# A change to a kernel

A Trainium2 kernel in raw Bass. Each change is traced through the code before it is run; then its result is given, and at the end why.

## The inputs

The reference program's inputs, by name, type and shape:

~~~text
L0_attn_hidden_states: float32 [4, 256, 512]
L0_attn_Wqkv: float32 [512, 544]
L0_attn_Wo: float32 [512, 512]
L0_ffn_router_w: float32 [512, 16]
L0_ffn_router_b: float32 [16]
L0_ffn_router_bias: float32 [16]
L0_ffn_ew1: float32 [16, 512, 128]
L0_ffn_eb1: float32 [16, 128]
L0_ffn_ew2: float32 [16, 512, 128]
L0_ffn_eb2: float32 [16, 128]
L0_ffn_ew3: float32 [16, 128, 512]
L0_ffn_eb3: float32 [16, 512]
L0_ffn_sw1: float32 [512, 256]
L0_ffn_sb1: float32 [256]
L0_ffn_sw2: float32 [512, 256]
L0_ffn_sb2: float32 [256]
L0_ffn_sw3: float32 [256, 512]
L0_ffn_sb3: float32 [512]
~~~

## The kernel

This version passes the check below. Parts that the changes do not touch are left out, as marked.

~~~python
from contextlib import ExitStack
import numpy as np
import concourse.bass as bass
from concourse import mybir
from concourse.alu_op_type import AluOpType as ALU
F32 = mybir.dt.float32
BF16 = mybir.dt.bfloat16
I32 = mybir.dt.int32
U32 = mybir.dt.uint32
ACT = mybir.ActivationFunctionType
AX_X = mybir.AxisListType.X
ds = bass.ds
P = 128
BATCH, SEQ, DIM = 4, 256, 512
TOKENS = BATCH * SEQ
NT = TOKENS // P
KC = DIM // P
E, GROUPS, INTER = 16, 4, 128
# ... lines 19 to 23 left out
EG = 4
# ... lines 25 to 27 left out
LAST = LEAD
# ... lines 29 to 32 left out
HEADS, HD = 32, 16
QT = SEQ // P
# ... lines 35 to 41 left out
R_REST = SPREAD * HD
# ... lines 43 to 58 left out
def shape_constants():
# ... lines 60 to 75 left out
    pos = np.arange(SEQ, dtype=np.float64)
    rows_q = np.concatenate([
        np.broadcast_to(bf16_parts(slopes)[:, :, None], (3, HEADS, SEQ)),
        bf16_parts(-slopes[:, None] * pos[None, :])])
    at = np.arange(SEQ)
    steps = [(t, n) for t in range(QT) for n in range(1, STEPS + 1)]
    step_q = np.stack([np.where((at // P == t) & (at % P // STEP < n), NEG, 0.0) for t, n in steps])
    step_k = np.stack([(at // P == t) & (at % P // STEP == n) for t, n in steps])
    rows_q = np.concatenate([rows_q, np.broadcast_to(step_q[:, None, :], (len(steps), HEADS, SEQ))]).astype(np.float32)
    rows_k = np.concatenate([np.tile(pos, (3, 1)), np.ones((3, SEQ)), step_k, np.ones((3, SEQ))])
    rows_k = np.repeat(rows_k[:, None, :], BATCH, 1).astype(np.float32)
    return {"const_f": const_f, "const_b": const_b, "rows_q": np.ascontiguousarray(rows_q), "rows_k": rows_k}
def build(nc, x_in, wqkv_in, wo_in, rw_in, rb_in, rbias_in, ew1, eb1, ew2, eb2, ew3, eb3,
          sw1, sb1, sw2, sb2, sw3, sb3, const_f, const_b, rows_q, rows_k, out):
    with ExitStack() as ctx:
        def sb(name, shape, dt=F32):
            return ctx.enter_context(nc.sbuf_tensor(name, shape, dt))
        sems = {}
        def sem(name):
            if name not in sems:
                sems[name] = ctx.enter_context(nc.semaphore(name))
            return sems[name]
        xn_dram = nc.dram_tensor("xn_dram", (TOKENS, DIM), F32).ap()
# ... lines 99 to 104 stand in the diff
        w3 = sb("w3", [P, E, DIM])
        turns = sb("turns", [P, KC * (DIM + 2 * HD)])
        sw12 = turns[:, 0:KC * 2 * SHARED].rearrange("p (c f) -> p c f", c=KC)
        wkv = turns[:, KC * 2 * SHARED:].rearrange("p (c f) -> p c f", c=KC)
        turns2 = sb("turns2", [P, KC * DIM])
        sw3s = turns2[:, 0:SHARED // P * DIM].rearrange("p (c d) -> p c d", d=DIM)
        wo = turns2[:].rearrange("p (c d) -> p c d", d=DIM)
        xg_first = turns2[:, SHARED // P * DIM:].rearrange("p (c d) -> p c d", d=DIM)
        rw = sb("rw", [P, KC, 2 * E])
        cf = sb("cf", [P, C_END])
        cb = sb("cb", [P, B_END], BF16)
        eb = sb("eb", [E, 2 * INTER])
        wj = sb("wj", [P, 2, KC, 2 * INTER])
        wq = wj[:].rearrange("p a c f -> p (a c f)").rearrange("p (c f) -> p c f", c=KC)
        shb = sb("shb", [P, 2, SHARED // P])
        e3x = sb("e3x", [GROWS, DIM], BF16)
        rbc = sb("rbc", [P, 2, E])
        neghalf = sb("neghalf", [P, NT])
        mark = sb("mark", [P, 1 + E // EG])
# ... lines 124 to 135 left out
        arena = sb("arena", [P, WORDS])
        used = {"ffn": 0, "att": 0}
        def view(kind, shape, dt=F32, at=None):
            n = int(np.prod(shape[1:]))
            words = n if dt != BF16 else (n + 1) // 2
            if at is None:
                at = used[kind]
                used[kind] += words
                assert used[kind] <= WORDS, (kind, used[kind])
            v = arena[0:shape[0], at:at + words]
            if dt != F32:
                v = v.bitcast(dt)
            if len(shape) == 2:
                return v
            names = "abcd"[:len(shape) - 1]
            return v.rearrange(f"p ({' '.join(names)}) -> p {' '.join(names)}",
                               **{c: s for c, s in zip(names, shape[1:])})
        xn = view("ffn", [P, NT, DIM])
        yg = view("ffn", [P, NT, CHOICES, DIM], at=0)
# ... lines 155 to 161 left out
        early = used["ffn"]
# ... lines 163 to 165 left out
        xg_at = used["ffn"]
        xg = view("ffn", [P, 2, DIM])
        xgT = view("ffn", [P, 2, KC, P])
        onehot_p = view("ffn", [P, CHOICES * NT, P], BF16, at=xg_at)
        onehot_j = view("ffn", [P, CHOICES * NT, 2, JP], BF16, at=xg_at + CHOICES * NT * P // 2)
        jcmp = view("ffn", [E, JP, E], at=xg_at + CHOICES * NT * P // 2 + CHOICES * NT * JP)
# ... lines 172 to 187 left out
        gate = view("ffn", [P, NT, E])
        grest = view("ffn", [P, NT, E])
        gparts = view("ffn", [P, NT, GROWS], BF16)
        cnt = view("ffn", [P, 4, E])
        cnti = view("ffn", [P, E], I32)
        slot = view("ffn", [P, CHOICES, NT])
        sloti = view("ffn", [P, CHOICES, NT], I32)
        sji = view("ffn", [P, 2, CHOICES * NT], I32)
        sjf = view("ffn", [P, 2, CHOICES * NT])
        listf = view("ffn", [P, JP])
        jexf = view("ffn", [E, JP])
        of_job = view("ffn", [E, JP])
        ebj = view("ffn", [P, 2, JP])
        jex = view("ffn", [1, JP], I32)
        jm = view("ffn", [1, 1], I32)
        later = view("ffn", [1, E // EG - 1])
# ... lines 204 to 209 stand in the diff
        nm = view("att", [P, QT, HEADS])
# ... lines 211 to 222 stand in the diff
        rb = view("att", [P, 2, SEQ], at=pr_at + KC * SEQ)
        qp = view("att", [P, 3, KC, SEQ], BF16, at=pr_at + 2 * 3 * 2 * P)
        def pr_blocks(par, pair):
            return pr[:, par, pair, :].rearrange("p (n h q) -> p n h q", n=3, h=2)
        ps = ctx.enter_context(nc.psum_tensor("ps", [P, 8, 512], F32))
        PS_GU, PS_HT, PS_Y, PS_XT, PS_MISC = 0, 2, 3, 5, 7
        ps_logit = ps[:, PS_MISC, 0:256].rearrange("p (c j e) -> p j c e", c=2, j=NT // 2)[:, :, :, 0:E]
        ps_rank = ps[:, PS_MISC, 256:384].rearrange("p (t e) -> p t e", e=E)
        ps_count = ps[:, PS_MISC, 384:384 + E]
        ps_list = ps[:, PS_MISC, 416:416 + 2 * JP]
        PS_ST, PS_S, PS_O, PS_A = 0, 4, 6, 7
        def z_bank(t):
            return PS_HT if t == 7 else PS_Y + t % 2
        def bc(ap, shape):
            return ap.to_broadcast(shape)
# ... lines 238 to 240 left out
        LN = ((range(0, NT // 2), range(NT // 2, NT)), tuple(range(QT * b, QT * (b + 1)) for b in range(BATCH)))
        ITEMS = (0, 1, None, 2, 3)
        K_RUNS = ((0, 3), (3, 2), (5, 1))
        FIRST_COUNTS = ((1, 2),) * 8 + ((2, 2),) * 2
        def first_heads(b, n):
            i = len(ITEMS) * (b - 2) + n
            at = sum(c for counts in FIRST_COUNTS[:i] for c in counts)
            half = at + FIRST_COUNTS[i][0]
            return range(at, half), range(half, half + FIRST_COUNTS[i][1])
# ... lines 250 to 253 left out
        def at_bank(b, t):
            return PS_S + 1 - t if b + 2 == BATCH else PS_O if b + 1 == BATCH and t == 1 else PS_A
        Q_INS = (16 * (len(QPART) + 1), 16 * len(QPART))
        def experts_in(eng, e, part):
            w = (ew1, ew2)[part]
            eng.dma_start(w12[:, e:e + EG, :, part * INTER:(part + 1) * INTER].rearrange("p e c f -> p (e c) f"),
                          w[e:e + EG].rearrange("e (c p) f -> p (e c) f", p=P)).then_inc(sem(f"ew_in{e // EG}"), 16)
        def k_rows(eng, b):
            eng.dma_start(kT[0:R_REST, b], k_dram[b].rearrange("d r t -> (d r) t")).then_inc(sem(f"q_in{b % 2}0"), 16)
        def ffn_sp(f):
            for t in range(NT):
                nc.sync.wait_ge(sem("xn"), NT * f + t + 1)
                nc.sync.dma_start(xn_dram[t * P:(t + 1) * P, :], xn[:, t, :]).then_inc(sem("xn_out"), 16)
            if f == 1:
                nc.sync.wait_ge(sem("a_wo"), NT)
# ... lines 269 to 277 stand in the diff
                    nc.sync.dma_start(w3[:, e:e + EG, :], ew3[e:e + EG].rearrange("e p d -> p e d")).then_inc(sem(f"ew_in{e // EG}"), 16)
            if f == 0:
                nc.sync.dma_start(wkv, wqkv_in[:, DIM:].rearrange("(c p) n -> p c n", p=P)).then_inc(sem("wqkv_in"), 16)
            nc.sync.wait_ge(sem("jex"), f + 1)
            rest = nc.sync.value_load(jm[:], min_val=JOBS_LEAST // 2 - AHEAD, max_val=JOBS // 2 - AHEAD)
            outs = nc.sync.to_reg(16 * rest + 32)
            nc.sync.wait_ge(sem(f"y_out{f}_1"), outs)
            nc.sync.wait_ge(sem(f"y_out{f}_0"), outs)
            nc.sync.wait_ge(sem("y_end"), 16 * (f + 1))
            def y_rows(tiles):
                for t in tiles:
                    nc.sync.dma_start(yg[:, t], y_dram.rearrange("(c n) d -> n c d", c=CHOICES)[t * P:(t + 1) * P]).then_inc(sem(f"yg{t}"), 16)
            y_rows(range(4))
            if f == 0:
                nc.sync.dma_start(wq, wqkv_in[:, 0:DIM].rearrange("(c p) n -> p c n", p=P)).then_inc(sem("wqkv_in"), 16)
# ... lines 293 to 298 left out
        def att_sp():
            sp = nc.sync
            def outs(b, items=range(len(ITEMS))):
                for n in items:
                    c = ITEMS[n]
                    sp.wait_ge(sem("parts"), len(ITEMS) * b + n + 1)
                    if c is None:
                        for at, count in K_RUNS:
                            sp.dma_start(k_dram[b, :, at:at + count], kp[:, 0:count]).then_inc(sem("k_out"), 16)
                    else:
                        sp.dma_start(q_dram[b, :, c * P:(c + 1) * P, :].rearrange("k p t -> p k t"), qp[:, :, c, :]).then_inc(sem(f"q_out{c}"), 16)
            def q_rows(b, first, last):
                p = b % 2
                for c in range(first // 8, last // 8):
                    sp.wait_ge(sem(f"q_out{c}"), 16 * (b + 1))
                if b >= 2:
                    sp.wait_ge(sem("st_done"), HEADS // 2 * (b - 2) + last // 2)
                for r in range(len(QPART)):
                    sp.dma_start(qside[r:R_REST:SPREAD, p, first:last],
                                 q_dram[b, QPART[r], first * HD:last * HD].rearrange("(h d) t -> d h t", d=HD)
                                 ).then_inc(sem(f"q_in{p}{0 if first == 0 else 1}"), 16)
                if first == 0:
                    sp.wait_ge(sem("k_out"), 16 * len(K_RUNS) * (b + 1))
                    k_rows(sp, b)
            def m_rows(b, half):
                p = b % 2
                heads = slice(half * HEADS // 2, (half + 1) * HEADS // 2)
                rows = [slice(q * HEADS + heads.start, q * HEADS + heads.stop) for q in range(QT)]
                sp.wait_ge(sem("m_parts"), 2 * b + half + 1)
                for q in range(QT):
                    sp.dma_start(m_dram[p, :, rows[q], :].rearrange("k r q -> r k q"), mp[rows[q]]).then_inc(sem("m_out"), 16)
                sp.wait_ge(sem("m_out"), 32 * (2 * b + half + 1))
                for q in range(QT):
                    sp.dma_start(qside[R_MAX:ROWS, p, heads, q * P:(q + 1) * P], m_dram[p, :, rows[q], :]).then_inc(sem(f"m_in{half}"), 16)
            outs(0, (0, 1, 2))
            sp.wait_ge(sem("comb"), NT // 2)
            q_rows(0, 0, HEADS // 2)
            outs(0, (3, 4))
            outs(1, (0, 1))
            q_rows(0, HEADS // 2, HEADS)
            outs(1, (2, 3, 4))
            sp.wait_ge(sem("comb"), NT)
            q_rows(1, 0, HEADS)
            outs(2)
            m_rows(0, 0)
# ... lines 344 to 359 stand in the diff
                odd_in(4 * b + 1)
                if b + 1 < BATCH:
                    m_rows(b + 1, 0)
                sums_of_even(4 * b + 2)
                odd_in(4 * b + 2)
                sums_of_even(4 * b + 3)
                if b + 2 < BATCH:
                    q_rows(b + 2, HEADS // 2, HEADS)
                odd_in(4 * b + 3)
                if b + 1 < BATCH:
                    m_rows(b + 1, 1)
        @block.sync
        def _(sp):
            for n in range(0, NT, 2):
                sp.dma_start(x[:, n:n + 2, :], x_in[n * P:(n + 2) * P, :].rearrange("(t p) d -> p t d", p=P)).then_inc(sem(f"x_in{n // 2}"), 16)
            sp.wait_ge(sem("pool_set"), 1)
            sp.dma_start(rw[:, :, 0:E], rw_in.rearrange("(c p) e -> p c e", p=P)).then_inc(sem("small_in"), 16)
            sp.dma_start(rbc[:, 0, :], rb_in.partition_broadcast(P)).then_inc(sem("small_in"), 16)
            sp.dma_start(rbc[:, 1, :], rbias_in.partition_broadcast(P)).then_inc(sem("small_in"), 16)
            sp.dma_start(shb[:, 0, :], sb1.rearrange("(c p) -> p c", p=P), allow_slow_non_contiguous=True).then_inc(sem("shb_in"), 16)
            sp.dma_start(shb[:, 1, :], sb2.rearrange("(c p) -> p c", p=P), allow_slow_non_contiguous=True).then_inc(sem("shb_in"), 16)
            for n in range(len(EPART)):
                sp.dma_start(e3f[n * E:(n + 1) * E, :], eb3).then_inc(sem("e3_in"), 16)
            sp.dma_start(e3f[len(EPART) * E:, :], sb3.partition_broadcast(len(EPART))).then_inc(sem("e3_in"), 16)
            sp.dma_start(eb[:, 0:INTER], eb1).then_inc(sem("bias_in"), 16)
            sp.dma_start(eb[:, INTER:], eb2).then_inc(sem("bias_in"), 16)
            experts_in(sp, 0, 1)
# ... lines 387 to 389 left out
            for t in range(NT):
                sp.wait_ge(sem("comb"), NT + t + 1)
                sp.dma_start(out[t * P:(t + 1) * P, :], x[:, t, :]).then_inc(sem("stored"), 16)
            sp.wait_ge(sem("stored"), 16 * NT)
        def bias_parts():
# ... lines 395 to 402 left out
            for n in range(2):
                link(pool.tensor_copy(e3x[:], e3f))
                link(pool.tensor_scalar(e3t, e3x[:], cf[0:GROWS, C_PART + n:C_PART + n + 1], None, ALU.mult))
# ... lines 406 to 423 left out
        def ln_rstd(f, n):
            nc.gpsimd.wait_ge(sem("var"), 2 * f + n + 1)
            at = slice(LN[f][n][0], LN[f][n][-1] + 1)
            nc.gpsimd.tensor_tensor(rstd[:, at], varE[:, at], neghalf[:, at], ALU.pow).then_inc(sem("rstd"), 1)
        def ffn_pool(f):
# ... lines 429 to 444 left out
            def scatter(rows, buf, done):
                pool.indirect_dma_start(y_dram, bass.IndirectOffsetOnAxis(ap=rows, axis=0), ysb[:, buf, :], None,
# ... lines 447 to 460 left out
            last = [pool.to_reg(2 * rest + k + 1) for k in range(LAST)]
            for k, done in enumerate(last):
                pool.wait_ge(sem("rowl"), f + 1)
                pool.wait_ge(sem(f"y_sb{f}"), done)
                par = k % 2
                if k == LAST - 1:
                    scatter(rowl[:, k:k + 1], 2, "y_end")
                else:
                    scatter(rowl[:, k:k + 1], par, f"y_out{f}_{par}")
# ... lines 470 to 472 left out
        def att_pool():
            pool = nc.gpsimd
            def parts(b, n):
                c, i = ITEMS[n], len(ITEMS) * b + n
                r, low = (rb[:, i % 2], qp[:, :, c, :]) if c is not None else (rb[0:HD, i % 2], kp)
# ... lines 478 to 515 left out
        def _(pool):
# ... lines 517 to 519 left out
            for g in range(1, E // EG):
# ... lines 521 to 527 left out
        def xnT_copy(f, t):
# ... lines 529 to 531 left out
            nc.scalar.copy(xnT[:, t].rearrange("p c q -> p (c q)"), ps[:, xn_bank(f, t), :]).then_inc(sem("xnT"), 1)
        def ffn_act(f):
# ... lines 534 to 547 left out
            act.copy(lgT[:], ps[:, PS_XT, 0:2 * P]).then_inc(sem("lgT"), 1)
            act.wait_ge(sem("lg"), f + 1)
            act.activation(t16[:].rearrange("p t e -> p (t e)"), lg[:].rearrange("p t e -> p (t e)"), ACT.Exp).then_inc(sem("rexp"), 1)
            def shared(first, last):
                for t in range(first, last):
                    if t == 4 + f:
                        for n in range(2):
                            act.wait_ge(sem("gt"), 2 * f + n + 1)
                            act.copy(gateT[:, 4 * n:4 * n + 4, :].rearrange("e t q -> e (t q)"), ps[0:GROWS, PS_XT + n, :]).then_inc(sem("gateT"), 1)
# ... lines 557 to 564 left out
            if f == 0:
                act.wait_ge(sem("need"), 1)
                counts = [act.value_load(need[0:1, g - 1:g], min_val=1, max_val=49) for g in range(1, E // EG)]
            shared(FIRST - 1, FIRST)
            if f == 0:
                act.wait_ge(sem("ew_in0"), 48)
                for g in range(1, E // EG):
                    act.wait_ge(sem(f"ew_in{g}"), counts[g - 1])
            def gather_copy(j, par):
                act.wait_ge(sem(f"xgt{f}"), j + 1)
                act.copy(xgT[:, par].rearrange("p c q -> p (c q)"), ps[:, PS_XT + par, :]).then_inc(sem(f"xgT{f}"), 1)
            def silu(j, par):
                act.wait_ge(sem(f"gu{f}"), j + 1)
                act.activation(sg[:, par, 0:INTER], ps[:, PS_GU + par, 0:P], ACT.Silu, bias=ebj[:, 0, ds(j, 1)]).then_inc(sem(f"silu{f}"), 1)
            def weights_copy(j, par, e):
                if not (type(j) is int and j < 2):
                    act.wait_ge(sem(f"gu{f}"), j - 1)
                act.copy(wj[:, par].rearrange("p c f -> p (c f)"), w12[:, ds(e, 1)].rearrange("p a c f -> p (a c f)")).then_inc(sem(f"wj{f}"), 1)
# ... lines 583 to 585 left out
            act.copy(ebj[:].rearrange("p n j -> p (n j)"), ps[:, PS_HT, 0:2 * JP]).then_inc(sem("ebj"), 1)
# ... lines 587 to 592 left out
            if f == 0:
                for g in range(1, E // EG):
# ... lines 595 to 607 left out
        def att_act():
            act = nc.scalar
            def xa_copy(b, tiles):
# ... lines 611 to 613 left out
                for t in tiles:
                    act.wait_ge(sem("a_xt"), QT * b + t + 1)
                    act.copy(xaT[b % 2][:, :, t * P:(t + 1) * P],
                             ps[:, xa_bank(b, t), :].rearrange("p (c q) -> p c q", c=KC)).then_inc(sem("a_xaT"), 1)
            def item(b, n):
                c = ITEMS[n]
                if c is None:
                    act.wait_ge(sem("a_k"), b + 1)
                    if b >= 1:
                        act.wait_ge(sem("k_out"), 16 * len(K_RUNS) * b)
                        act.wait_ge(sem("a_v"), b)
                    act.mul(kp[:, 0, :], ps[0:HD, PS_A, 0:SEQ], HD ** -0.5)
                    act.copy(kvT[:], ps[0:2 * HD, PS_A, 0:SEQ]).then_inc(sem("kvT"), 1)
                else:
                    act.wait_ge(sem("a_q"), KC * b + c + 1)
                    if b >= 1:
                        act.wait_ge(sem(f"q_out{c}"), 16 * b)
# ... lines 631 to 641 stand in the diff
                    act.copy(odd[:], ps[:, PS_O, 0:SEQ]).then_inc(sem("oT"), 1)
            def exps(n):
                if n == 0:
                    act.wait_ge(sem("a_q"), KC * BATCH)
                    act.wait_ge(sem("a_k"), BATCH)
                    act.wait_ge(sem("parts"), len(ITEMS) * BATCH)
                if n == 1:
                    for c in range(KC):
                        act.wait_ge(sem(f"q_out{c}"), 16 * BATCH)
                if n >= 2:
                    act.wait_ge(sem("pv"), n - 1)
                for pair in range(2):
                    act.wait_ge(sem("st_done"), 2 * n + pair + 1)
                    bank = PS_ST + 2 * pair
                    act.activation(pr[:, n % 2, pair, :], ps[:, bank:bank + 2, :].rearrange("p a b -> p (a b)")[:, 0:768], ACT.Exp).then_inc(sem("exp"), 1)
            xa_copy(0, (0, 1))
# ... lines 658 to 678 left out
        def _(act):
            act.dma_start(cf[:], const_f).then_inc(sem("cf_in"), 16)
            act.wait_ge(sem("pool_set"), 2)
            act.copy(mark[:, 0:1], neghalf[:, 0:1])
# ... lines 683 to 697 left out
        def ln_stats(f, n):
# ... lines 699 to 708 left out
            at = slice(tiles[0], tiles[-1] + 1)
            dve.tensor_scalar(varE[:, at], mv[:, at, 1], EPS, None, ALU.add).then_inc(sem("var"), 1)
        def ln_rows(f, t):
            dve = nc.vector
            dve.wait_ge(sem("rstd"), 2 * f + 1 + [t in tiles for tiles in LN[f]].index(True))
            dve.tensor_scalar(xn[:, t, :], x[:, t, :], mv[:, t, 0:1], rstd[:, t:t + 1],
                              ALU.subtract, ALU.mult).then_inc(sem("xn"), 1)
        def ffn_dve(f):
# ... lines 717 to 723 left out
            def shared_h(t):
# ... lines 725 to 729 left out
                dve.scalar_tensor_tensor(out=hidden[t // 2 % 2][:, t % 2, :], in0=ps[:, PS_GU + t % 2, SHARED:],
                                         scalar=shb[:, 1, t % 2:t % 2 + 1], in1=sg[:, t % 2, :],
                                         op0=ALU.add, op1=ALU.mult).then_inc(sem("s_h"), 1)
# ... lines 733 to 762 left out
            def scores():
                dve.wait_ge(sem("rexp"), f + 1)
                link(dve.tensor_reduce(red[:], t16[:], AX_X, ALU.add))
                link(dve.reciprocal(red[:], red[:]))
                link(dve.tensor_tensor(t16[:], t16[:], bc(red[:, :, None], [P, NT, E]), ALU.mult))
                link(dve.tensor_tensor(sc[:], t16[:], bc(rbc[:, 1:2, :], [P, NT, E]), ALU.add))
            def groups(between):
# ... lines 770 to 783 left out
                link(dve.tensor_scalar(keep[:], keep[:], -NEG, NEG, ALU.mult, ALU.add))
# ... lines 785 to 787 left out
            def experts():
# ... lines 789 to 795 left out
                dve.tensor_scalar(hv[:], etop[:, :, 0:CHOICES], 0.5, None, ALU.mult)
# ... lines 797 to 800 left out
            def gates():
                dve.tensor_tensor(t16[:], oh[:, 1], bc(etop[:, :, 1:2], [P, NT, E]), ALU.mult)
                link(dve.tensor_tensor(lg[:], oh[:, 0], bc(etop[:, :, 0:1], [P, NT, E]), ALU.mult))
                dve.tensor_tensor(gate[:], lg[:], t16[:], ALU.add).then_inc(sem("gate"), 1)
            def weights_needed():
                link(dve.tensor_tensor(later[:], iota[0:1, EG:E:EG], bc(jexf[0:1, 2:3], [1, E // EG - 1]), ALU.is_le))
                dve.tensor_scalar(need[:], later[:], 48.0, 1.0, ALU.mult, ALU.add).then_inc(sem("need"), 1)
            def slots(between):
# ... lines 809 to 829 left out
                link(dve.tensor_scalar(cnt[:, 3, :], cnt[:, 3, :], float(P), None, ALU.mult))
                link(dve.tensor_tensor(t16[:], ps_rank, bc(cnt[:, 3:4, :], [P, NT, E]), ALU.add))
                for c in range(CHOICES):
                    ins = dve.tensor_tensor(oh[:, c], oh[:, c], t16[:], ALU.mult)
# ... lines 834 to 844 left out
                link(dve.tensor_scalar(onehot_j[:, :, 0, :], onehot_j[:, :, 1, :], cf[:, C_PIDX:C_PIDX + 1], None, ALU.mult))
                dve.tensor_tensor(onehot_j[:, :, 1, :], onehot_j[:, :, 1, :], bc(cf[:, C_ROW:C_ROW + n, None], [P, n, JP]),
                                  ALU.mult).then_inc(sem("onehot"), 1)
# ... lines 848 to 854 left out
            def shared_x(t):
                dve.wait_ge(sem("s_z"), NT * f + t + 1)
                dve.scalar_tensor_tensor(out=x[:, t, :], in0=ps[:, z_bank(t), :], scalar=0.5, in1=x[:, t, :],
                                         op0=ALU.mult, op1=ALU.add).then_inc(sem("s_x"), 1)
            def pairs_x(t):
# ... lines 860 to 864 left out
                link(dve.scalar_tensor_tensor(out=x[:, t, :], in0=yg[:, t, 0, :], scalar=hv[:, t, 0:1], in1=x[:, t, :],
                                              op0=ALU.mult, op1=ALU.add))
                dve.scalar_tensor_tensor(out=x[:, t, :], in0=yg[:, t, 1, :], scalar=hv[:, t, 1:2], in1=x[:, t, :],
                                         op0=ALU.mult, op1=ALU.add).then_inc(sem("comb"), 1)
            def biases_x(t):
                dve.wait_ge(sem("c"), BIASED * f + t + 1)
                dve.wait_ge(sem("s_x"), NT * f + t + 1)
                dve.scalar_tensor_tensor(out=x[:, t, :], in0=ps[:, PS_XT + t % 2, :], scalar=0.5, in1=x[:, t, :],
                                         op0=ALU.mult, op1=ALU.add).then_inc(sem("biased"), 1)
# ... lines 874 to 900 left out
            def gated(j, par):
                dve.wait_ge(sem(f"silu{f}"), j + 1)
                dve.scalar_tensor_tensor(out=hj[:, par, :], in0=ps[:, PS_GU + par, P:2 * P], scalar=ebj[:, 1, ds(j, 1)], in1=sg[:, par, 0:P],
                                         op0=ALU.add, op1=ALU.mult).then_inc(sem(f"h{f}"), 1)
            def rows_out(j, par, first=False):
                dve.wait_ge(sem(f"y{f}"), j + 1)
                if not first:
                    dve.wait_ge(sem(f"y_out{f}_{par}"), first_stores(j, par))
                dve.tensor_copy(ysb[:, par, :], ps[:, PS_Y + par, :]).then_inc(sem(f"y_sb{f}"), 1)
            def last_rows_out(j, par):
                dve.wait_ge(sem(f"y{f}"), j + 1)
                dve.tensor_copy(ysb[:, 2, :], ps[:, PS_Y + par, :]).then_inc(sem(f"y_sb{f}"), 1)
            def first_stores(j, par):
                return 8 * (j - par)
# ... lines 915 to 960 left out
        def att_norm(b):
# ... lines 962 to 965 left out
            for q in range(QT):
                t = QT * b + q
                dve.tensor_scalar(xa[b % 2][:, q, :], x[:, t, :], mv[:, t, 0:1], rstd[:, t:t + 1],
                                  ALU.subtract, ALU.mult).then_inc(sem("a_xn"), 1)
        def att_dve(pairs_x, shared_h, shared_x):
            dve = nc.vector
            link = link_a
            def rest(b, n):
# ... lines 974 to 976 left out
                if c is None:
                    dve.wait_ge(sem("kvT"), b + 1)
                    dve.scalar_tensor_tensor(out=rb[0:HD, i % 2], in0=kvT[0:HD, :], scalar=HD ** -0.5, in1=kp[:, 0, :],
                                             op0=ALU.mult, op1=ALU.subtract).then_inc(sem("rest"), 1)
                else:
                    dve.wait_ge(sem("q1"), KC * b + c + 1)
                    dve.tensor_tensor(rb[:, i % 2], ps[:, PS_ST + c, 0:SEQ], qp[:, 0, c, :], ALU.subtract).then_inc(sem("rest"), 1)
            def values(b):
                dve.wait_ge(sem("a_v"), b + 1)
                dve.tensor_copy(vv[:, b, :, 1:2 * HD:2], ps[:, PS_A, SEQ:SEQ + QT * 2 * HD].rearrange("p (t d) -> p t d", t=QT)[:, :, HD:]).then_inc(sem("v_in"), 1)
            def maxima(b, h, bank):
                dve.wait_ge(sem("s_done"), HEADS * b + h + 1)
                dve.tensor_reduce(m3[:, h:h + 1, :], ps[:, bank, 0:3 * P].rearrange("p (n k) -> p n k", n=3),
                                  AX_X, ALU.max).then_inc(sem("s_max"), 1)
            def maxima_signed(b, half):
                hs = slice(half * HEADS // 2, (half + 1) * HEADS // 2)
                dve.wait_ge(sem("s_max"), HEADS * b + hs.stop)
                link(dve.tensor_tensor(m3[:, hs, 1], m3[:, hs, 1], m3[:, hs, 2], ALU.max))
                dve.tensor_scalar(nm[:, 0, hs], m3[:, hs, 0], -1.0, None, ALU.mult)
                dve.tensor_scalar(nm[:, 1, hs], m3[:, hs, 1], -1.0, None, ALU.mult).then_inc(sem("m_nm"), 1)
            def maxima_parts(b, half):
                n = 2 * b + half
                dve.wait_ge(sem("m_t"), n + 1)
                if n >= 1:
                    dve.wait_ge(sem("m_out"), 32 * n)
                src = ps[0:QT * HEADS, m_bank(b, half), 0:P]
                link(dve.tensor_copy(mp[:, 0, :], src))
# ... lines 1004 to 1015 stand in the diff
                dve.tensor_tensor(x[:, at, :], ps[:, at_bank(b, t), :], x[:, at, :], ALU.add).then_inc(sem("att_x"), 1)
            def row_stats(t):
                dve.wait_ge(sem("att_x"), t + 1)
                dve.bn_stats(st[:, t, :], x[:, t, :]).then_inc(sem("stats"), 1)
            pairs_x(0)
            pairs_x(1)
            att_stats(0)
            shared_h(7)
            att_norm(0)
            shared_x(6)
            pairs_x(2)
            shared_x(7)
            pairs_x(3)
            att_stats(1)
            dve.memset(nm[:], 0.0)
# ... lines 1031 to 1061 left out
                    for h in late_heads[1:]:
                        maxima(0, h, PS_S + 1 + h % 2)
                    if n == 3:
                        values(b)
                    if (b, n) == (3, 0):
                        maxima_signed(0, 0)
            maxima_signed(0, 1)
            maxima_parts(0, 1)
            for b in range(BATCH):
                more = b + 1 < BATCH
                for q in range(HEADS // 4):
                    n = 8 * b + q
                    if q == 0 and b >= 1:
                        maxima_signed(b, 1)
                    if q == 4 and more:
                        maxima_signed(b + 1, 0)
# ... lines 1078 to 1086 stand in the diff
                    if more:
                        maxima(b + 1, 4 * q + 2, PS_S)
                        maxima(b + 1, 4 * q + 3, PS_S + 1)
                    if q == 0 and b >= 1:
# ... lines 1091 to 1113 stand in the diff
                row_stats(QT * (BATCH - 1) + t)
        @block.vector
        def _(dve):
            att_dve(*ffn_dve(0))
            ffn_dve(1)
        def xn_turn(f, t):
            pe = nc.tensor
            pe.wait_ge(sem("xn"), NT * f + t + 1)
            if t >= 2:
                pe.wait_ge(sem("xnT"), NT * f + t - 1)
            for c in range(KC):
                ins = pe.transpose(ps[:, xn_bank(f, t), c * P:(c + 1) * P], xn[:, t, c * P:(c + 1) * P], ident)
            ins.then_inc(sem("xt"), 1)
        def shared_up(f, t, parts=(0, 1)):
            pe = nc.tensor
            pair, half = t // 2, t % 2
            if t >= 2:
                pe.wait_ge(sem("s_h"), NT * f + t - 1)
            for part in parts:
                cols = slice(part * SHARED + half * P, part * SHARED + half * P + P)
# ... lines 1134 to 1138 left out
        def ffn_pe(f):
# ... lines 1140 to 1235 left out
            def turn(j, par, n):
                first = type(j) is int and j in (2, 3)
                pe.wait_ge(sem(f"xg{f}_{j if first else par}"), n)
                rows = xg_first if first else xg
                for c in range(KC):
                    ins = pe.transpose(ps[:, PS_XT + par, c * P:(c + 1) * P], rows[:, par, c * P:(c + 1) * P], ident)
# ... lines 1242 to 1244 left out
            def up(j, par, before=None):
# ... lines 1246 to 1249 left out
                for n in range(2):
                    o = ps[:, PS_GU + par, n * P:(n + 1) * P]
                    for c in range(KC):
                        ins = pe.matmul(o, wj[:, par, c, n * INTER:(n + 1) * INTER], xgT[:, par, c, :], start=(c == 0), stop=(c == KC - 1))
                ins.then_inc(sem(f"gu{f}"), 1)
            def down(j, par, e, before=None):
# ... lines 1256 to 1258 left out
                pe.matmul(ps[:, PS_Y + par, :], hj[:, par, :], w3[:, ds(e, 1), :], start=True, stop=True).then_inc(sem(f"y{f}"), 1)
# ... lines 1260 to 1294 left out
        def att_pe(shared_down):
# ... lines 1296 to 1304 left out
            def q_product(b, c, chunks=range(KC)):
# ... lines 1306 to 1311 left out
                for k in chunks:
                    ins = pe.matmul(ps[:, PS_ST + c, 0:SEQ], wq[:, k, c * P:(c + 1) * P], xaT[b % 2][:, k, :], start=(k == 0), stop=(k == KC - 1))
                if KC - 1 in chunks:
                    ins.then_inc(sem("a_q"), 1)
            def kv_product(b, chunks=range(KC)):
                if 0 in chunks and b >= 1:
                    pe.wait_ge(sem("v_in"), b)
                for k in chunks:
                    ins = pe.matmul(ps[0:2 * HD, PS_A, 0:SEQ], wkv[:, k, :], xaT[b % 2][:, k, :], start=(k == 0), stop=(k == KC - 1))
                if KC - 1 in chunks:
                    ins.then_inc(sem("a_k"), 1)
            def v_turn(b):
                pe.wait_ge(sem("kvT"), b + 1)
                for q in range(QT):
                    ins = pe.transpose(ps[:, PS_A, SEQ + q * 2 * HD:SEQ + (q + 1) * 2 * HD], kvT[:, q * P:(q + 1) * P], cf[0:2 * HD, C_ID:C_ID + 2 * HD])
# ... lines 1327 to 1350 left out
                          qside[0:ROWS, p, 2 * g:2 * g + 2, :].rearrange("r h (t q) -> r h t q", t=QT), start=True, stop=True)
                pe.matmul(ps[:, bank + 1, 0:2 * P], kT[0:ROWS, b, P:2 * P], qside[0:ROWS, p, 2 * g:2 * g + 2, P:2 * P],
                          start=True, stop=True).then_inc(sem("st_done"), 1)
            def weigh(n):
                b = n // 8
                pe.wait_ge(sem("sel"), 2 * n + 2)
                if n >= 1:
                    pe.wait_ge(sem("oT"), n)
                for k in range(QT):
                    for h in range(4):
                        o = ps[32 * h:32 * h + 32, PS_O, k * P:SEQ].rearrange("p (t q) -> p t q", q=P)
                        ins = pe.matmul(o, vv[:, b, k, 1 - n % 2:1 - n % 2 + 2 * HD], pr_blocks(n % 2, h // 2)[:, k * QT:(k + 1) * QT - k, h % 2, :],
                                        start=(k == 0), stop=True, skip_group_check=True)
                ins.then_inc(sem("pv"), 1)
            def max_turn(b, half):
# ... lines 1366 to 1372 stand in the diff
            def first_scores(heads):
                for h in heads:
                    if h == 0:
                        pe.wait_ge(sem("a_xaT"), QT * 2)
                        pe.wait_ge(sem("rows_in"), 32)
                    scores(0, h, PS_S + 1 + h % 2)
            for t in range(QT):
                xa_turn(0, t)
            shared_down(NT - 1)
            pe.wait_ge(sem("wqkv_in"), 32)
            for b in range(BATCH):
                for n, c in enumerate(ITEMS):
                    product = (lambda chunks: kv_product(b, chunks)) if c is None else (lambda chunks: q_product(b, c, chunks))
                    if b < 2:
                        product(range(KC))
# ... lines 1388 to 1403 left out
            pe.wait_ge(sem("v_in"), BATCH)
            max_turn(0, 1)
            pe.wait_ge(sem("rest"), len(ITEMS) * BATCH)
            for b in range(BATCH):
                more = b + 1 < BATCH
                for q in range(HEADS // 4):
                    n = 8 * b + q
                    if (b, q) == (0, 0):
                        pe.wait_ge(sem("rows1_in"), 16)
                    if (b, q) == (1, 1):
                        pe.wait_ge(sem("wo_in"), 32)
                    if (b, q) == (0, 0):
                        pe.wait_ge(sem("m_parts"), 1)
                    if more:
                        scores(b + 1, 4 * q, PS_S)
# ... lines 1419 to 1424 stand in the diff
                    if more:
                        scores(b + 1, 4 * q + 3, PS_S + 1)
                    if n == 1:
                        pe.wait_ge(sem("s_max"), HEADS)
                    if n >= 1:
                        weigh(n - 1)
                    if q == 0 and b >= 1:
                        if b >= 2:
                            pe.wait_ge(sem("att_x"), QT * (b - 1))
                        max_turn(b, 1)
# ... lines 1435 to 1463 stand in the diff
            weigh(last)
# ... lines 1465 to 1470 stand in the diff
                out_part(BATCH - 1, t, KC - 2)
            xn_turn(1, 4)
            xn_turn(1, 5)
            for t in range(QT):
                out_part(BATCH - 1, t, KC - 1)
            pe.wait_ge(sem("exp"), 2 * 8 * BATCH)
            shared_up(1, 0)
            shared_up(1, 1, (0,))
        @block.tensor
        def _(pe):
            pe.wait_ge(sem("cf_in"), 16)
            att_pe(ffn_pe(0))
            ffn_pe(1)(NT - 1)
_INS = ['L0_attn_hidden_states', 'L0_attn_Wqkv', 'L0_attn_Wo', 'L0_ffn_router_w', 'L0_ffn_router_b', 'L0_ffn_router_bias',
        'L0_ffn_ew1', 'L0_ffn_eb1', 'L0_ffn_ew2', 'L0_ffn_eb2', 'L0_ffn_ew3', 'L0_ffn_eb3',
        'L0_ffn_sw1', 'L0_ffn_sb1', 'L0_ffn_sw2', 'L0_ffn_sb2', 'L0_ffn_sw3', 'L0_ffn_sb3']
def kernel(**inputs):
# ... lines 1488 to 1495 left out
    for name, a in named.items():
# ... lines 1497 to 1499 left out
        args.append(nc.dram_tensor(f"in_{name}_dram", a.shape, _mybir.dt.from_np(a.dtype), kind="ExternalInput").ap())
    args.append(nc.dram_tensor("out_0_dram", (TOKENS, DIM), _mybir.dt.float32, kind="ExternalOutput").ap())
    build(nc, *args)
    r = _run(nc, [arrays], core_ids=[0])
    return r.results[0]["out_0_dram"].reshape(BATCH, SEQ, DIM)
~~~

## The check

Each version is built for the chip and then run in the instruction-level simulator with its race detector on. The run must end, and the outputs must be finite and agree with the reference within bounds. A version can fail by a data race, a semaphore race, a deadlock, NaN or inf, wrong values, a read of memory that it has not written, or a refusal by the build. The simulator fills memory that was never written with NaN and refuses most reads of bytes that still belong to an earlier tile.

## Change 1, to the kernel above

~~~diff
--- before.py
+++ after.py
@@ -99,6 +99,7 @@
         y_dram = nc.dram_tensor("y_dram", (ROWS_Y, DIM), F32).ap()
         q_dram = nc.dram_tensor("q_dram", (BATCH, 3, DIM, SEQ), BF16).ap()
         k_dram = nc.dram_tensor("k_dram", (BATCH, HD, len(KPART), SEQ), BF16).ap()
+        r_dram = nc.dram_tensor("r_dram", (P, SEQ), F32).ap()
         m_dram = nc.dram_tensor("m_dram", (2, 3, QT * HEADS, P), BF16).ap()
         x = sb("x", [P, NT, DIM])
         w12 = sb("w12", [P, E, KC, 2 * INTER])
@@ -204,6 +205,7 @@
         need = view("ffn", [1, E // EG - 1], I32)
         qside = view("att", [P, 2, HEADS, SEQ], BF16)
         kT = view("att", [P, BATCH, SEQ], BF16)
+        kp_at = used["att"]
         kp = view("att", [HD, 3, SEQ], BF16)
         odd = view("att", [P, SEQ])
         m3 = view("att", [P, HEADS, 3])
@@ -211,12 +213,13 @@
         mr = view("att", [QT * HEADS, P])
         mp = view("att", [QT * HEADS, 3, P], BF16)
         vv = view("att", [P, BATCH, QT, 2 * HD + 2])
+        sums = (view("att", [P, SEQ], at=kp_at), view("att", [P, SEQ], at=used["att"]))
         kvT = view("att", [2 * HD, SEQ])
         used["att"] = max(used["att"], early)
         aT = [view("att", [P, KC, SEQ]) for _ in range(2)]
         xa = [a.rearrange("p c t -> p (c t)").rearrange("p (t d) -> p t d", t=QT) for a in aT[::-1]]
         xaT0 = view("att", [P, KC, SEQ])
-        even, sums = xaT0[:, 0:2], xaT0[:, 2:4]
+        inverse = xaT0
         pr_at = used["att"]
         pr = view("att", [P, 2, 2, 3 * 2 * P])
         xaT = (xaT0, view("att", [P, KC, SEQ], at=pr_at))
@@ -269,9 +272,6 @@
                 nc.sync.dma_start(sw3s, sw3.rearrange("(c p) d -> p c d", p=P)).then_inc(sem("wo_in"), 16)
             if f == 0:
                 for e in range(0, E, EG):
-                    if e + EG == E:
-                        for j in range(4):
-                            nc.sync.wait_ge(sem(f"xg0_{j}"), 16)
                     for part in range(2):
                         if e > 0:
                             experts_in(nc.sync, e, part)
@@ -344,16 +344,36 @@
             outs(3)
             m_rows(0, 1)
             def sums_of_even(p):
+                b, c = p // KC, p % KC
+                last = b + 1 == BATCH
                 sp.wait_ge(sem("oT"), 2 * p + 1)
-                sp.dma_start(sums[0::2, p % 2], even[1::2, p % 2]).then_inc(sem(f"even_sums{p % 2}"), 16)
+                if last and c >= 2:
+                    sp.wait_ge(sem("normed"), p - KC)
+                into, rows = (sums[(c + 1) % 2], slice(0, P, 2)) if last else (sums[b % 2], slice(2 * c, P, 32) if c else slice(0, P, 2))
+                sp.dma_start(into[rows], aT[b % 2][rows.start + 1::rows.step, c]).then_inc(sem(f"even_sums{p % 2}"), 16)
             def odd_in(p):
+                b, c = p // KC, p % KC
+                last = b + 1 == BATCH
                 sp.wait_ge(sem("oT"), 2 * p + 2)
-                sp.dma_start(sums[1::2, p % 2], odd[0::2]).then_inc(sem(f"odd_in{p % 2}"), 16)
+                into, rows = (sums[(c + 1) % 2], slice(0, P, 2)) if last else (sums[b % 2], slice(2 * c, P, 32) if c else slice(0, P, 2))
+                sp.dma_start(into[rows.start + 1::rows.step], odd[rows]).then_inc(sem(f"odd_in{p % 2}"), 16)
                 sp.wait_ge(sem(f"even_sums{p % 2}"), 16 * (p // 2 + 1))
-                sp.dma_start(even[1::2, p % 2], odd[1::2]).then_inc(sem(f"odd_in{p % 2}"), 16)
+                sp.dma_start(aT[b % 2][1::2, c], odd[1::2]).then_inc(sem(f"odd_in{p % 2}"), 16)
+            def inverses(b):
+                sp.wait_ge(sem("a_rec"), b + 1)
+                if b >= 1:
+                    sp.wait_ge(sem("normed"), b)
+                sp.dma_start(r_dram, sums[b % 2]).then_inc(sem("r_out"), 16)
+                sp.wait_ge(sem("r_out"), 16 * (b + 1))
+                for h in range(4):
+                    for g in range(2):
+                        at = 32 * h + g
+                        sp.dma_start(inverse[at:32 * h + 32:2], r_dram[at:at + 2 * KC:2].partition_broadcast(HD)).then_inc(sem("r_in"), 16)
             for b in range(BATCH):
                 sums_of_even(4 * b)
                 odd_in(4 * b)
+                if b >= 1:
+                    inverses(b - 1)
                 sums_of_even(4 * b + 1)
                 if b + 2 < BATCH:
                     q_rows(b + 2, 0, HEADS // 2)
@@ -631,11 +651,12 @@
                     act.copy(qp[:, 0, c, :], ps[:, PS_ST + c, 0:SEQ]).then_inc(sem("q1"), 1)
             def outputs(n):
                 p = n // 2
+                b, c = p // KC, p % KC
                 act.wait_ge(sem("pv"), n + 1)
                 if n % 2 == 0:
-                    if p >= 2:
-                        act.wait_ge(sem("normed"), p - 1)
-                    act.copy(even[:, p % 2], ps[:, PS_O, 0:SEQ]).then_inc(sem("oT"), 1)
+                    if b >= 2 and c == 0:
+                        act.wait_ge(sem("a_wo"), QT * (b - 1))
+                    act.copy(aT[b % 2][:, c, :], ps[:, PS_O, 0:SEQ]).then_inc(sem("oT"), 1)
                 else:
                     if p >= 1:
                         act.wait_ge(sem(f"odd_in{(p - 1) % 2}"), 32 * ((p - 1) // 2 + 1))
@@ -1004,12 +1025,22 @@
                 link(dve.tensor_tensor(mr[:], src, mp[:, 0, :], ALU.subtract))
                 link(dve.tensor_copy(mp[:, 1, :], mr[:]))
                 dve.tensor_tensor(mp[:, 2, :], mr[:], mp[:, 1, :], ALU.subtract).then_inc(sem("m_parts"), 1)
-            def normalise(p):
+            def invert(b):
+                for par in range(2):
+                    dve.wait_ge(sem(f"even_sums{par}"), 32 * (b + 1))
+                    dve.wait_ge(sem(f"odd_in{par}"), 64 * (b + 1))
+                dve.reciprocal(sums[b % 2], sums[b % 2]).then_inc(sem("a_rec"), 1)
+            def normalise(b):
+                dve.wait_ge(sem("r_in"), 16 * 8 * (b + 1))
+                dve.tensor_tensor(aT[b % 2], aT[b % 2], inverse, ALU.mult).then_inc(sem("normed"), 1)
+            def normalise_last(c):
+                p, b = KC * (BATCH - 1) + c, BATCH - 1
                 dve.wait_ge(sem(f"even_sums{p % 2}"), 16 * (p // 2 + 1))
                 dve.wait_ge(sem(f"odd_in{p % 2}"), 32 * (p // 2 + 1))
-                dve.reciprocal(sums[:, p % 2], sums[:, p % 2]).then_inc(sem("a_rec"), 1)
-                dve.wait_ge(sem("a_rec"), p + 1)
-                dve.tensor_tensor(aT[p // KC % 2][:, p % KC, :], even[:, p % 2], sums[:, p % 2], ALU.mult).then_inc(sem("normed"), 1)
+                s = sums[(c + 1) % 2]
+                dve.reciprocal(s, s).then_inc(sem("a_rec"), 1)
+                dve.wait_ge(sem("a_rec"), b + c + 1)
+                dve.tensor_tensor(aT[b % 2][:, c, :], aT[b % 2][:, c, :], s, ALU.mult).then_inc(sem("normed"), 1)
             def residual(b, t):
                 dve.wait_ge(sem("a_wo"), QT * b + t + 1)
                 at = QT * b + t
@@ -1078,9 +1109,11 @@
                     if more:
                         maxima(b + 1, 4 * q, PS_S)
                         maxima(b + 1, 4 * q + 1, PS_S + 1)
-                    if n >= 4 and n % 2 == 0:
-                        normalise(n // 2 - 2)
-                    if q == 4 and b >= 1:
+                    if q == 2 and b >= 1:
+                        invert(b - 1)
+                    if q in (4, 6) and not more:
+                        normalise_last(q // 2 - 2)
+                    if q == 6 and b >= 1:
                         residual(b - 1, 0)
                     if q == 0 and b >= 2:
                         residual(b - 2, 1)
@@ -1091,23 +1124,25 @@
                         maxima_parts(b, 1)
                     if q == 4 and more:
                         maxima_parts(b + 1, 0)
-                    if q in (1, 2) and b >= 2:
-                        row_stats(QT * (b - 2) + q - 1)
-                    if q == 2 and b >= 2:
+                    if q == 4 and b >= 1:
+                        normalise(b - 1)
+                    if q == 7 and b >= 1:
+                        row_stats(QT * (b - 1))
+                    if q == 1 and b >= 2:
+                        row_stats(QT * (b - 2) + 1)
                         ln_stats(1, b - 2)
                     if b + 1 == BATCH and q in (3, 4, 5, 6):
                         if q == 3:
                             dve.wait_ge(sem("st_done"), HEADS // 2 * b)
                         ln_rows(1, q - 3)
-                    if b + 1 == BATCH and q == 6:
+                    if b + 1 == BATCH and q == 7:
                         residual(b - 1, 1)
-                        for t in range(QT * (b - 1), QT * b):
-                            row_stats(t)
+                        row_stats(QT * (b - 1) + 1)
                         ln_stats(1, b - 1)
-            normalise(4 * BATCH - 2)
+            normalise_last(KC - 2)
             ln_rows(1, 4)
             ln_rows(1, 5)
-            normalise(4 * BATCH - 1)
+            normalise_last(KC - 1)
             for t in range(QT):
                 residual(BATCH - 1, t)
             for t in range(QT):
@@ -1366,7 +1401,7 @@
                 pe.wait_ge(sem("m_nm"), 2 * b + half + 1)
                 pe.transpose(ps[0:QT * HEADS, m_bank(b, half), 0:P], nm[:].rearrange("p t h -> p (t h)"), ident).then_inc(sem("m_t"), 1)
             def out_part(b, t, c):
-                pe.wait_ge(sem("normed"), KC * b + c + 1)
+                pe.wait_ge(sem("normed"), b + 1 if b + 1 < BATCH else b + c + 1)
                 ins = pe.matmul(ps[:, at_bank(b, t), :], aT[b % 2][:, c, t * P:(t + 1) * P], wo[:, c, :], start=(c == 0), stop=(c == KC - 1))
                 if c == KC - 1:
                     ins.then_inc(sem("a_wo"), 1)
@@ -1419,6 +1454,10 @@
                     scores_t(b, 2 * q)
                     if more:
                         scores(b + 1, 4 * q + 1, PS_S + 1)
+                    if q == 5 and b >= 1 and more:
+                        pe.wait_ge(sem("m_parts"), 2 * b + 3)
+                        out_part(b - 1, 0, 0)
+                        out_part(b - 1, 0, 1)
                     if more:
                         scores(b + 1, 4 * q + 2, PS_S)
                     scores_t(b, 2 * q + 1)
@@ -1435,29 +1474,25 @@
                     if q == 4 and more:
                         if b == 0:
                             pe.wait_ge(sem("m_parts"), 2)
-                        else:
-                            pe.wait_ge(sem("att_x"), QT * (b - 1) + 1)
                         max_turn(b + 1, 0)
                     if b >= 1 and more:
-                        if q in (1, 5):
-                            pe.wait_ge(sem("m_parts"), 2 * b + 2 + q // 4)
-                        for c in ((), (0,), (1, 2), (3,))[q % 4]:
-                            out_part(b - 1, q // 4, c)
+                        if q == 5:
+                            out_part(b - 1, 0, 2)
+                            out_part(b - 1, 0, 3)
+                        if q == 6:
+                            pe.wait_ge(sem("att_x"), QT * (b - 1) + 1)
+                        if q >= 6:
+                            out_part(b - 1, 1, 2 * q - 12)
+                            out_part(b - 1, 1, 2 * q - 11)
                     if not more:
-                        if q == 0:
+                        if q == 5:
                             pe.wait_ge(sem("s_max"), HEADS * BATCH)
-                        if q < 4:
-                            out_part(b - 1, 0, q)
-                        if q == 4:
-                            out_part(b - 1, 1, 0)
-                            out_part(b - 1, 1, 1)
-                        if q == 5:
-                            out_part(b - 1, 1, 2)
-                            out_part(b - 1, 1, 3)
-                        if q == 6:
+                        if q in (5, 6):
+                            for c in range(KC):
+                                out_part(b - 1, q - 5, c)
+                        if q == 7:
                             pe.wait_ge(sem("m_parts"), 2 * b + 2)
-                        if q >= 6:
-                            out_part(b, 0, q - 6)
+                            out_part(b, 0, 0)
             last = 8 * BATCH - 1
             pe.wait_ge(sem("att_x"), QT * (BATCH - 1))
             xn_turn(1, 0)
@@ -1465,6 +1500,7 @@
             for t in range(1, 4):
                 xn_turn(1, t)
             pe.wait_ge(sem("oT"), last + 1)
+            out_part(BATCH - 1, 0, 1)
             for c in range(KC - 2):
                 out_part(BATCH - 1, 1, c)
             for t in range(QT):
~~~

### Trace

1. The hunks in order.
   - `r_dram` is added, (128, 256) F32.
   - `kp_at` records where `kp` starts in the arena.
   - `sums` becomes two [P, SEQ] views, one at `kp_at` and one at the offset that `kvT` then takes. `even` goes, and `inverse` names `xaT0`.
   - Four waits on `xg0_{j}` before the last expert group go.
   - `sums_of_even` and `odd_in` now read and write `aT` and `sums`, with a new wait on `normed` for the last batch. `inverses(b)` is new (`a_rec`, `normed`, `r_out`, `r_in`).
   - `outputs` copies even turns into `aT[b % 2][:, c, :]`, with a wait on `a_wo`.
   - DVE gets `invert(b)`, `normalise(b)` and `normalise_last(c)` in place of `normalise(p)`, and the loop placements move.
   - PE's `out_part` takes new `normed` targets, and the calls move between q = 0..7.

2. Shape of the sums. BATCH = 4, KC = 512 // 128 = 4, and each pair p = 4b + c has two turns. With c = 0 the row slice is 0::2, so `sums[0::2]` takes `aT[1::2]` and `sums[1::2]` takes `odd[0::2]`. All 128 rows are therefore written before `dve.reciprocal`. With c = 1 the slice is 2::32, rows 2, 34, 66, 98 from `aT` rows 3, 35, 67, 99, and odd goes into rows 3, 35, 67, 99. Row 32h + 2c + g thus holds the sum of pair c, head h, parity g.

3. Do the c = 1 writes race with the c = 0 writes over the same rows? On the even side, `odd_in(4b)` waits for `even_sums0` before the queue reaches `sums_of_even(4b + 1)`. On the odd side, ACT waits for `odd_in{(p - 1) % 2}` at 32 * ((p - 1) // 2 + 1) before it copies the next `odd` and increments `oT`, and SP waits on that `oT`. Both sides are ordered by completion counts.

4. `inverses(b)`. For h = 0, g = 0 the destination is partitions 0, 2, .., 30, which is 16 rows of 4 x 256. The source is `r_dram[0:8:2]`, four rows broadcast to HD = 16. Eight DMAs give 128 per batch, and `normalise(b)` waits for `16 * 8 * (b + 1)`. The load of `inverse` follows `r_out` at 16 * (b + 1). For b >= 1 the wait on `normed` at b protects the old `inverse`. These counts agree.

5. Does `sums[0]` overlap `kp` while the `k_out` stores of batch 3 still read it? `kp` holds 384 words on 16 partitions and `sums[0]` takes the first 256 of them. The Trainium skill's DMA page says that two DMAs on one queue are not ordered in completion, so issue order on SP alone is not enough. The printed total wait of 192 on `k_out` lies in `q_rows(3, 0, ..)`, after `sums_of_even(0)`. The ACT lines around the first turns are left out and could hold such a wait. This remains a possible race only.

6. The `normed` counter, taken over the whole run. Increments: `normalise(b)` adds one for the whole batch and is called under `if q == 4 and b >= 1:` as `normalise(b - 1)`, so for batches 0, 1, 2. That makes 3. `normalise_last(c)` adds one each for c = 0, 1 (under `if q in (4, 6) and not more:`), then `KC - 2` and `KC - 1` after the loop. That makes 4 more, so the final value is 7.

7. Does every wait on `normed` stay at or below 7? PE: `b + 1 if b + 1 < BATCH else b + c + 1` gives 1, 2, 3, then 4, 5, 6, 7. These match the increments exactly and confirm the total. SP in `inverses(b)`: 1 and 2 for b = 1, 2. SP in `sums_of_even`: `if last and c >= 2: sp.wait_ge(sem("normed"), p - KC)`. In the last batch p = 12 + c. For c = 2, p = 14 and the target is 14 - 4 = 10. For c = 3, p = 15 and the target is 11.

8. Can the 10 be met by any route? The reuse being guarded is `sums[1]`, last held by pair 12, whose `normalise_last(0)` brings `normed` to 4. A target of 10 can be reached only by a counter that steps more often, such as once per pair, as the removed `normalise(p)` did. In the new code only 3 + 2 = 5 increments can come before DVE reaches `normalise_last(KC - 2)`. That call waits for `even_sums0` at 16 * (14 // 2 + 1) = 128, which needs the `even_sums0` increment from `sums_of_even(14)`. SP issues that DMA after its wait. So SP waits for `normed` at 10, and DVE stands at 5 waiting for SP. Even with DVE free, 7 is the ceiling.

9. What follows from the stall? `odd_in(14)` is never issued. ACT therefore stops before its copy for turn 31, which needs `odd_in0` at 32 * 8 = 256. PE never gets past `pe.wait_ge(sem("oT"), last + 1)`, the output stores sit behind SP's stalled wait, and nothing ends.

10. Remaining places, briefly. `outputs` writes `aT[b % 2]` for b >= 2 after `a_wo` reaches 2(b - 1), which is 2 for b = 2: both products of batch 0 have read that buffer. For b = 3 the target is 4, and PE issues batch 1's products in q = 5..7 of b = 2, before turn 24, so no cycle arises there. `inverse` first lands in `xaT0` well after the last product from it, since PE waits for all `rest` before the batch loop. The second `sums` view covers `kvT`, whose last readers also come before that loop. The removed `xg0_{j}` waits stood before the last expert load, and the gathers that they count sit in left-out lines.

11. Weighing. The overlap of `kp` and `sums[0]` is a doubt that step 5 leaves open. The wait in `sums_of_even(14)` asks for 10 from a semaphore whose printed increments total 7, and its own DMA gates two of those seven. That holds on every schedule. The forecast is a run that hangs in the last batch, with SP at `normed`.

Verdict before the run: it deadlocks (chance of passing: 3 in 100).

### Result

The version failed with a data race.

~~~text
RaceCondition: Single-core race (core 0)
WRITE(arena) without proper synchronization with prior op READ(arena) which is PE instruction #1324, but this WRITE is only synchronized with PE instructions through #1287.
Prior Instruction I-5303 :  PE Matmult wait:S[normed]>=3 out=[dt.float32@ps_set+2560:[[4096, 128], [1, 512]]] in=[dt.float32@turns2_set:[[2048, 128], [1, 512]], dt.float32@arena_set+10496:[[16912, 128], [1, 128]]] start_tensor_calc=True stop_tensor_calc=False tile_size=(128, 128) tile_position=(0, 0) 
Current Instruction I-3134 : DVE TensorTensor wait:S[r_in]>=384 out=[dt.float32@arena_set+10496:[[16912, 128], [1, 1024]]] in=[dt.float32@arena_set+10496:[[16912, 128], [1, 1024]], dt.float32@arena_set+12544:[[16912, 128], [1, 1024]]] op=AluOpType.mult  update:S[normed]++1
~~~

## Trying a fix

The DVE write waits for `r_in` at 384, so it is `normalise(2)`. The earlier PE read of `aT[0]` waits for `normed` at 3, so it is an `out_part(2, ..)`. Only `normalise(0)` and `normalise(1)` precede b = 3, q = 4. There the added `if q in (4, 6) and not more:` runs `normalise_last(0)` first, and its increment makes 3 before `normalise(2)` has written. The repair tried here is to make `normalise(2)` the third increment. Moving the last-batch call behind it does so and leaves batches 0 to 2 alone. The same counter is misread in `sums_of_even`: `p - KC` asks for 10 and 11, as steps 7 and 8 found for a total of 7. Pair 12 frees `sums[1]` at 4 and pair 13 frees `sums[0]` at 5, which is `b + c - 1`.

~~~diff
--- before.py
+++ after.py
@@ -349,5 +349,5 @@
                 sp.wait_ge(sem("oT"), 2 * p + 1)
                 if last and c >= 2:
-                    sp.wait_ge(sem("normed"), p - KC)
+                    sp.wait_ge(sem("normed"), b + c - 1)
                 into, rows = (sums[(c + 1) % 2], slice(0, P, 2)) if last else (sums[b % 2], slice(2 * c, P, 32) if c else slice(0, P, 2))
                 sp.dma_start(into[rows], aT[b % 2][rows.start + 1::rows.step, c]).then_inc(sem(f"even_sums{p % 2}"), 16)
@@ -1112,6 +1112,4 @@
                     if q == 2 and b >= 1:
                         invert(b - 1)
-                    if q in (4, 6) and not more:
-                        normalise_last(q // 2 - 2)
                     if q == 6 and b >= 1:
                         residual(b - 1, 0)
@@ -1127,4 +1125,6 @@
                     if q == 4 and b >= 1:
                         normalise(b - 1)
+                    if q in (4, 6) and not more:
+                        normalise_last(q // 2 - 2)
                     if q == 7 and b >= 1:
                         row_stats(QT * (b - 1))
~~~

DVE now raises `normed` to 3 with `normalise(2)` and to 4 with pair 12, so PE's targets name the right writes. SP's targets become 4 and 5, both reached before its own DMAs gate anything. `normalise_last(1)` now follows `residual(2, 0)`, whose products need only `normed` at 3, so no cycle forms. The remaining risk is the tail, which the run has not reached: `sums` now shares arena words with feed-forward views in left-out lines. That risk looks small. Chance of passing: 85 in 100.

The patched version passed the check.

The run confirms that both mends together end with right values and no reported race; neither mend was tested alone, and the patched version was not run on a chip. The patch cures the fault. The feed-forward views whose words `sums` could share stand partly in left-out lines, so that risk was weighed and not traced. The reuse of `kp` by `sums[0]` stays open.

## Why change 1 failed

The rule, from the code: a wait for at least a count names a value and not a call, so for the wait to cover a call, that value must not be reachable on any schedule before the call's work is done. Before the change `normalise(p)` added one per pair, in pair order, so each value of `normed` named one pair. The change lets two calls with different steps share the counter. On a chip (not run), PE could multiply unnormalised rows; the Trainium skill's architecture page calls unsynced access to the same memory a real hazard.

The trace in hindsight. Step 7 went wrong. It said that PE's targets "match the increments exactly", which compares totals and does not ask which call makes the third increment. Step 8 then states that `normalise_last(0)` brings `normed` to 4; in the failing version it brings it to 3. The order can be read from the two DVE hunks.

The hang of step 8 is still sound arithmetic: targets 10 and 11 exceed the total of 7. No run shows it, because the run of that version ended with the race report. The patched version removes it with `b + c - 1`.

Step 5's overlap of `kp` and `sums[0]` stands in lines that the patched version leaves alone. The simulator raised nothing there, which settles nothing about the chip.

To carry over. When a change lets different calls increment one semaphore, write down in the engine's program order which call makes each value, and check that no wait's value can be reached before the call that the wait needs. Comparing the targets with the total is not enough.
